# A change to a kernel

A Trainium2 kernel in raw Bass. Each change is traced through the code before it is run; then its result is given, and at the end why.

## The kernel

This version passes the check below. Parts that the changes do not touch are left out, as marked.

~~~python
from contextlib import ExitStack
import numpy as np
import concourse.bass as bass
from concourse import mybir
ALU = mybir.AluOpType
ACT = mybir.ActivationFunctionType
AX = mybir.AxisListType
F32 = mybir.dt.float32
F16 = mybir.dt.float16
I32 = mybir.dt.int32
P = 128
EXPONENT = 0x7F800000
LN_EPS = 1e-5
RMS_EPS = float(np.finfo(np.float32).eps)
OUT_NORM_EPS = 1e-6
TINY = 1e-30
X_SCALE = 2.0 ** 11
W_SCALE = 2.0 ** 15
QKV_SCALE = 2.0 ** 6
SCORE_SCALE = 2.0 ** -20
def macaron_kernel(nc, x, qkv_w, qkv_norm_w, proj_w, proj_norm_w, norm_w, s, w1, w2, w3, out):
    B, T, D = x.shape
    H = w1.shape[0]
    HEADS = s.shape[0]
    HD = D // HEADS
    TT = T // P
    KT = D // P
    HT = H // P
    HG = P // HD
    GROUPS = HEADS // HG
    QKV_T = 3 * D // P
    PROJ_T = D // P
    QK_SCALE = float(HD) ** -0.5
    STAGES = 4
    FOURTHS = 4
    BUTTERFLIES = HT.bit_length() - 1
    assert (D, T, HG, QKV_T, PROJ_T, HT) == (512, 512, 4, 12, 4, 16)
    HID_SCALE = W_SCALE / D
    ctx = ExitStack()
    with ctx:
        def sb(name, shape, dt=F32):
            return ctx.enter_context(nc.sbuf_tensor(name, shape, dt))
        def sem(name):
            return ctx.enter_context(nc.semaphore(name))
# ... lines 45 to 63 left out
        at, offsets, start = {}, {}, 0
# ... lines 65 to 68 left out
        x1 = at["x1"].rearrange("p (t d) -> p t d", t=TT)
        x2 = at["x2"].rearrange("p (t d) -> p t d", t=TT)
# ... lines 71 to 73 left out
        BLOCKS = 3
# ... lines 75 to 81 left out
        parts_dram = nc.dram_tensor("parts_dram", [2, 2, P, 2, T], F16, kind="Internal").ap()
        x1_dram = nc.dram_tensor("x1_dram", [2, P, TT, D], F32, kind="Internal").ap()
        x2_dram = nc.dram_tensor("x2_dram", [2, P, TT, D], F32, kind="Internal").ap()
        res = work[:, offsets["qs"]:offsets["qs"] + TT * D].rearrange("p (t d) -> p t d", t=TT)
        def values(buffer):
            return buffer.rearrange("p t d -> p (t d)").bitcast(F16).rearrange("p (t g a e) -> p t g a e", t=TT, g=GROUPS, a=2)
# ... lines 88 to 98 left out
        w_parts = [hid[:, 0], hid[:, 1]] + [cent[:, b].bitcast(F16).rearrange("p (a d) -> p a d", a=2) for b in (1, 2)]
        keep = ([wqkv[:].rearrange("p k d -> p (k d)")[:, 2 * T * i:2 * T * (i + 1)] for i in range(6)]
                + [wproj[:].rearrange("p k d -> p (k d)")[:, 2 * T * i:2 * T * (i + 1)] for i in range(2)]
                + [at["x1"].bitcast(F16)[:, 2 * T * i:2 * T * (i + 1)] for i in range(4)]
                + [work[:, first + KT * H + T * i:first + KT * H + T * (i + 1)].bitcast(F16) for i in range(2)])
        first_hid = [v.rearrange("p (a t) -> p a t", a=2) for v in keep] + [hid[:, 0], hid[:, 1]]
        ident = sb("ident", [P, P])
        ident16 = sb("ident16", [P, P], F16)
# ... lines 107 to 130 left out
        o_scale = sb("o_scale", [P, 1])
        proj_scale = sb("proj_scale", [P, 1])
        stat = sb("stat", [P, 2 * TT, 6])
        mean = sb("mean", [P, TT])
        ms = sb("ms", [P, 3, 2 * TT])
# ... lines 136 to 138 left out
        def bank(name):
            return ctx.enter_context(nc.psum_tensor(name, [P, 512], F32))
        g_bank, l_bank = bank("g_bank"), bank("l_bank")
        d_bank = [bank(f"d_bank{t}") for t in range(TT)]
        a_bank = [bank("a_bank0"), bank("a_bank1")]
        had_bank = [g_bank, l_bank]
        a_bank16 = [b[:].bitcast(F16).rearrange("p (a k t) -> p a k t", a=2, k=KT) for b in a_bank]
        x_loaded, y_stored = sem("x_loaded"), sem("y_stored")
        g_ready, l_ready, d_ready = sem("g_ready"), sem("l_ready"), sem("d_ready")
        d_step = sem("d_step")
        gate_ready, hfull_ready = sem("gate_ready"), sem("hfull_ready")
        hi_ready, lo_ready = sem("hi_ready"), sem("lo_ready")
        res_done = sem("res_done")
        a_ready = [sem("a_ready0"), sem("a_ready1")]
        a_free = [sem("a_free0"), sem("a_free1")]
        ln_stats, ln_small, ln_veps, ln_rstd = sem("ln_stats"), sem("ln_small"), sem("ln_veps"), sem("ln_rstd")
        ln_cent, ln_norm = sem("ln_cent"), sem("ln_norm")
        ln_hi, ln_lo = sem("ln_hi"), sem("ln_lo")
        flipped = [sem("flipped0"), sem("flipped1")]
        q_hi, q_lo, q_dec = sem("q_hi"), sem("q_lo"), sem("q_dec")
        q_stored, k_stored = sem("q_stored"), sem("k_stored")
        q_moved, k_moved = sem("q_moved"), sem("k_moved")
        x1_stored, x1_back, x2_stored, x2_back = sem("x1_stored"), sem("x1_back"), sem("x2_stored"), sem("x2_back")
        k_hi, k_lo, kd_hi, kd_lo = sem("k_hi"), sem("k_lo"), sem("kd_hi"), sem("kd_lo")
        sc_hi, sc_lo = sem("sc_hi"), sem("sc_lo")
        o_stats, o_scaled, o_small = sem("o_stats"), sem("o_scaled"), sem("o_small")
        state_done = sem("state_done")
        rows_loaded, x_next_loaded = sem("rows_loaded"), sem("x_next_loaded")
        w_loaded = [sem(f"w_loaded{b}") for b in range(STAGES)]
        w2_loaded = [sem(f"w2_loaded{t}") for t in range(KT)]
        qst_loaded = sem("qst_loaded")
        wst_loaded = [sem(f"wst_loaded{q}") for q in range(FOURTHS)]
        pool_const, dve_const, act_const = sem("pool_const"), sem("dve_const"), sem("act_const")
        pool_chain, dve_chain = sem("pool_chain"), sem("dve_chain")
        w_ss, w_sc = sem("w_ss"), sem("w_sc")
        w_hi, w_lo = sem("w_hi"), sem("w_lo")
        w_turned = [sem(f"w_turned{b}") for b in range(4)]
        w2_ss, w2_but, w2_tops, w2_all, w2_f = sem("w2_ss"), sem("w2_but"), sem("w2_tops"), sem("w2_all"), sem("w2_f")
        w2_had, w2_hi, w2_lo = sem("w2_had"), sem("w2_hi"), sem("w2_lo")
        q_sum, q_all, q_scales, q_scaled, q_tern = (sem("q_sum"), sem("q_all"), sem("q_scales"), sem("q_scaled"),
                                                    sem("q_tern"))
        decay_numbers, decay_rates, decay_exp = sem("decay_numbers"), sem("decay_rates"), sem("decay_exp")
        decay_top, decay_fit = sem("decay_top"), sem("decay_fit")
        def feed_forward(i, which, slots, base=0):
            steps = [("begin", i)]
            for j in range(HT):
                steps += [("gate", j)] + slots.get(base + 3 * j, []) + [("lin", j)] + slots.get(base + 3 * j + 1, [])
                if j:
                    steps += [("down", j - 1)]
                steps += [("low", j)] + slots.get(base + 3 * j + 2, [])
            return steps + [("down", HT - 1)] + [("resid", (which, t)) for t in range(TT)]
        def turned_steps(which):
            pre = [("stat", which)] + [("prep", (which, t)) for t in range(3)]
            tr0 = [("turn", (which, 0)), ("prep", (which, 3)), ("turn", (which, 1))]
            tr1 = [("turn", (which, 2)), ("turn", (which, 3))]
            return pre, tr0, tr1
        def norm_steps(which):
            pre = [("stat", which), ("prep", (which, 0))]
            tr0 = [("split", (which, 0)), ("prep", (which, 1)), ("split", (which, 1)), ("prep", (which, 2))]
            tr1 = [("split", (which, 2)), ("prep", (which, 3)), ("split", (which, 3))]
            return pre, tr0, tr1
        def add(slots, at, steps):
            slots.setdefault(at, []).extend(steps)
        def attention_slots(slots, b, period, lead):
            for g in range(GROUPS):
                add(slots, b - lead, [("q", g)])
                add(slots, b - lead + 1, [("qlow", g), ("k", g)])
                add(slots, b - lead + 2, [("klow", g)])
                if g == 0:
                    add(slots, b - 3, [("v", 0), ("v", 1)])
                    add(slots, b - 2, [("v", 2), ("v", 3)])
                add(slots, b - 1, [("kturn", g)])
                add(slots, b, [("score", (g, 0))])
                add(slots, b + 1, [("kv", g), ("score", (g, 1)), ("state", g)])
                for c in range(TT):
                    add(slots, b + 2 + c, [("pv", (g, c))] + ([("score", (g, c + 2))] if c < TT - 2 else []))
                end = b + 2 + TT
                b += period
            add(slots, end + 1, [("ostat", 0), ("ostat", 1)])
            add(slots, end + 2, [("ostat", 2), ("ostat", 3)])
            pre, tr0, tr1 = norm_steps("o")
            add(slots, end + 3, pre)
            add(slots, end + 4, tr0)
            add(slots, end + 5, tr1 + [("fetch", 0)])
            add(slots, end + 7, [("proj", 0), ("proj", 1)])
            add(slots, end + 8, [("proj", 2), ("proj", 3), ("keep", 0)])
            return end + 8
        def norm_slots(slots, at, which, gap=2):
            steps = norm_steps(which)
            for i in range(3):
                add(slots, at + gap * i, steps[i])
        def first_slots():
            slots = {}
            norm_slots(slots, 0, "qkv", 1)
            add(slots, 3, [("early", 0)])
            attention_slots(slots, 8, 8, 4)
            norm_slots(slots, 13, "third")
            return slots
        def middle_slots(last):
            slots = {}
            norm_slots(slots, 0, "ffn2")
            norm_slots(slots, 6, "qkv")
            at = attention_slots(slots, 18, 14, 6)
            add(slots, at - 2, [("back", 0)])
            if last:
                norm_slots(slots, at + 2, "ffn2x")
                norm_slots(slots, at + 8, "qkv7")
            else:
                norm_slots(slots, at + 4, "ffn1")
            return slots
        def last_slots():
            slots = {}
            at = attention_slots(slots, 4, 8, 4)
            add(slots, at - 2, [("back", 0)])
            norm_slots(slots, at + 1, "ffn2", 1)
            assert at + 3 <= 3 * HT - 2
            return slots
        SCALED = [slice(0, 1), slice(1, 2)] + [slice(j, j + 2) for j in range(2, HT, 2)]
        def scaled(j):
            return 1 + next(n for n, js in enumerate(SCALED) if j < js.stop)
        W2_SUMS, Q_SUMS = (0, 1, 3, 4, 6, 7, 9, 10), (4, 8, 11, 14)
        def first_steps():
            pre, tr0, tr1 = turned_steps("ffn1")
            steps = [("begin", 0), ("wsum", 0), ("wscale", 0), pre[0], ("wprep", 0), ("wprep", 1)]
            steps += pre[1:] + [("wsum", 1)] + tr0 + tr1 + [("wscale", 1), ("wprep", 2), ("wprep", 3)]
            steps += [("wsum", 2), ("wsum", 3), ("wscale", 2)]
            flies = [(t, st) for t in range(KT) for st in range(BUTTERFLIES)]
            n_pre, n_tr0, n_tr1 = norm_steps("next")
            for j in range(HT):
                steps += [("gate", j)]
                if j < HT - 2:
                    steps += [("wprep", 2 * j + 4)]
                if j < HT - 4:
                    steps += [("wsum", j + 4)]
                steps += [("lin", j)]
                if j < HT - 2:
                    steps += [("wprep", 2 * j + 5)]
                if j < HT - 4 and j % 2:
                    steps += [("wscale", (j + 5) // 2)]
                if j in W2_SUMS:
# ... lines 279 to 301 left out
            for j in range(HT):
                steps += [("down", j)] + slots.get(j, [])
            return steps + [("resid", ("ffn1", t)) for t in range(TT)]
        FIRST = first_steps()
        WITH_FIRST_ATTENTION = feed_forward(0, "ffn1", first_slots())
        MIDDLE = feed_forward(0, "ffn1", middle_slots(False)) + feed_forward(1, "ffn2", middle_slots(False), 3 * HT)
        LAST_MIDDLE = feed_forward(0, "ffn1", middle_slots(True)) + feed_forward(1, "ffn2", middle_slots(True), 3 * HT)
        WITH_LAST_ATTENTION = feed_forward(0, "ffn2", last_slots())
        LAST = feed_forward(0, "ffn2", {10: [("back", 0)]})
        def bank_use(step, arg):
            if step == "turn":
                return arg[1] % 2, 2
            if step == "v":
                return arg % 2, 2
            if step == "proj":
                return arg % 2, 1
            if step in ("w2turn", "qturn"):
                return arg % 2, 1
            if step == "pv":
                return (1, 1) if arg[1] == 0 else None
            return {"q": (0, 1), "k": (0, 1), "score": (0, 1), "kturn": (1, 1), "kv": (1, 1)}.get(step)
        def count_uses(steps):
            fills, copies, uses, before = [0, 0], [0, 0], {}, {}
            for step, arg in steps:
                before[step, arg] = tuple(copies)
                use = bank_use(step, arg)
                if use:
                    uses[step, arg] = (use[0], fills[use[0]])
                    fills[use[0]] += 1
                    copies[use[0]] += use[1]
                elif step == "pv":
                    uses[step, arg] = uses["pv", (arg[0], 0)]
            return uses, before, tuple(fills), tuple(copies)
        USES = {id(x): count_uses(x)
                for x in (FIRST, WITH_FIRST_ATTENTION, MIDDLE, LAST_MIDDLE, WITH_LAST_ATTENTION, LAST)}
        class FeedForward:
            def __init__(self, n, which, batch, x):
                self.n, self.which, self.batch, self.x, self.source = n, which, batch, x, None
        class Place:
            def __init__(self, steps, fills, copies, norms, ffns, attn=0):
                self.steps, self.ffns, self.attn, self.fills, self.copies = steps, ffns, attn, fills, copies
                self.uses, self.before, self.all_fills, self.all_copies = USES[id(steps)]
# ... lines 344 to 356 left out
            def filled(self, step, arg):
                b, n = self.uses[step, arg]
                return b, self.fills[b] + (n + 1)
            def copied(self, step, arg, b):
                return self.copies[b] + self.before[step, arg][b]
            def after(self):
                return ([a + n for a, n in zip(self.fills, self.all_fills)],
                        [a + n for a, n in zip(self.copies, self.all_copies)])
        def known_zero(v):
            return isinstance(v, int) and v <= 0
        PLAN = [(FIRST, 0, (("ffn1", 0, xt),)), (WITH_FIRST_ATTENTION, 0, (("ffn1", 1, xt),))]
# ... lines 368 to 370 left out
        def program(eng, run):
            counts, n = ([0, 0], [0, 0]), 0
            norms = dict.fromkeys(("all", "ln", "ffn1", "qkv", "o", "ffn2"), 0)
            for steps, attn, ffns in PLAN:
                ffns = [FeedForward(n + i, *f) for i, f in enumerate(ffns)]
                n += len(ffns)
                place = Place(steps, *counts, norms, ffns, attn)
                run(place)
                counts = place.after()
        def norm_source(which):
            return {"ffn1": xin, "next": x_next, "third": x1, "qkv": x1, "qkv7": x1}.get(which, x2)
        def norm_target(steps, which):
            return {"ffn2": xt, "ffn2x": yt, "third": yt, "qkv": zt, "qkv7": zt, "o": zt}.get(which, xt if steps is FIRST else yt)
        def flips(m, t):
            return 16 * (2 * (m - 1) + t // 2 + 1)
        def hidden(place, j):
            return first_hid[j] if place.steps is FIRST else hid[:, j % 2]
        block = ctx.enter_context(nc.Block())
        @block.sync
        def _(sp):
            def load_chunk(j):
                for m, mat in enumerate((w1, w3)):
                    sp.dma_start(stage[:, j % STAGES, m, :], mat[P * j:P * (j + 1), :]).then_inc(w_loaded[j % STAGES], 16)
            def quarter(q):
                src = qkv_w[q * D:(q + 1) * D, :] if q < 3 else proj_w
                return src.rearrange("(c p) d -> p c d", p=P)
            def load_half(q, half):
                rows_h = slice(2 * half, 2 * half + 2)
                sp.dma_start(qst[:, rows_h, :], quarter(q)[:, rows_h, :]).then_inc(qst_loaded, 16)
            def load_w2(t, half):
                cols = slice(half * H // 2, (half + 1) * H // 2)
                sp.dma_start(w2n[:, t, cols], w2[P * t:P * (t + 1), cols]).then_inc(w2_loaded[t], 16)
# ... lines 403 to 410 left out
            for c in range(HT):
# ... lines 412 to 420 left out
                if c in q_loads:
                    q, half = q_loads[c]
                    if q and half == 0:
                        sp.wait_ge(q_sum, q)
                    load_half(q, half)
                if c == 12:
                    sp.dma_start(x_next, x[1].rearrange("(t p) d -> p t d", p=P)).then_inc(x_next_loaded, 16)
                if c == HT - 1:
                    for dst, src in ((qnw_row, qkv_norm_w), (nw_row, norm_w), (pw_row, proj_norm_w), (s_row, s)):
                        sp.dma_start(dst[:], src.rearrange("(a n) -> a n", a=1).partition_broadcast(P)).then_inc(rows_loaded, 16)
            sp.wait_ge(w2_had, HT)
            for q in range(FOURTHS):
                sp.dma_start(wst[:, 4 * q:4 * q + 4, :], quarter(q)).then_inc(wst_loaded[q], 16)
            x_tiles = x.rearrange("b (t p) d -> (b t) p d", p=P)
            out_tiles = out.rearrange("b (t p) d -> (b t) p d", p=P)
            def run(place):
                for step, arg in place.steps:
                    if step == "begin":
                        f = place.ffns[arg]
                    elif step == "resid" and arg == ("ffn1", TT - 1):
                        sp.wait_ge(res_done, TT * (f.n + 1))
                        if f.batch >= 2:
                            sp.wait_ge(x1_back, 16 * (f.batch - 1))
                        sp.dma_start(x1_dram[f.batch % 2], x1).then_inc(x1_stored, 16)
                        if f.batch < B - 1:
                            sp.dma_start(xin[:], x_tiles[bass.ds((f.batch + 1) * TT, TT)].rearrange("t p d -> p t d")
                                         ).then_inc(x_loaded, 16)
                    elif step == "resid" and place.steps is LAST:
                        t = arg[1]
                        sp.wait_ge(res_done, TT * f.n + t + 1)
                        sp.dma_start(out_tiles[f.batch * TT + t], res[:, t, :]).then_inc(y_stored, 16)
                    elif step == "resid" and arg == ("ffn2", TT - 1):
                        sp.wait_ge(res_done, TT * (f.n + 1))
                        sp.dma_start(out_tiles[bass.ds(f.batch * TT, TT)].rearrange("t p d -> p t d"), res).then_inc(y_stored, 16)
                    elif step == "early":
                        sp.wait_ge(ln_norm, TT * (place.norm["qkv"] + 1))
                        sp.wait_ge(x1_stored, 16)
                        sp.dma_start(x1, x[2].rearrange("(t p) d -> p t d", p=P)).then_inc(x_next_loaded, 16)
                    elif step == "fetch":
                        sp.wait_ge(ln_norm, TT * (place.norm["o"] + 1))
                        sp.wait_ge(x1_stored, 16 * (place.attn + 1))
                        sp.dma_start(x2, x1_dram[place.attn % 2]).then_inc(x1_back, 16)
                    elif step == "keep":
                        for t in (TT - 2, TT - 1):
                            b, _ = place.filled("proj", t)
                            sp.wait_ge(a_free[b], place.copied("proj", t, b) + 1)
                        if place.attn >= 2:
                            sp.wait_ge(x2_back, 16 * (place.attn - 1))
                        sp.dma_start(x2_dram[place.attn % 2], x2).then_inc(x2_stored, 16)
                    elif step == "back":
                        if place.steps is not LAST:
                            b, fill = place.filled("score", (GROUPS - 1, TT - 1))
                            sp.wait_ge(a_ready[b], fill)
                        batch = place.ffns[-1].batch
                        if batch:
                            sp.wait_ge(y_stored, 16 * batch)
                        sp.wait_ge(x2_stored, 16 * (batch + 1))
                        sp.dma_start(res, x2_dram[batch % 2]).then_inc(x2_back, 16)
                    elif step == "qlow":
                        ag = place.attn * GROUPS + arg
                        sp.wait_ge(q_lo, ag + 1)
                        if ag >= 2:
                            sp.wait_ge(q_moved, 16 * BLOCKS * (ag - 1))
                        sp.dma_start(parts_dram[ag % 2, 0], q_parts[:]).then_inc(q_stored, 16)
                    elif step == "klow":
                        g = arg
                        ag = place.attn * GROUPS + g
                        sp.wait_ge(k_lo, ag + 1)
                        if ag >= 2:
                            sp.wait_ge(k_moved, 16 * BLOCKS * (ag - 1))
                        sp.dma_start(parts_dram[ag % 2, 1], k_parts[:]).then_inc(k_stored, 16)
                        if g:
                            b, fill = place.filled("score", (g - 1, TT - 1))
                            sp.wait_ge(a_ready[b], fill)
                        elif place.attn >= 2:
                            sp.wait_ge(y_stored, 16 * (place.attn - 1))
                        sp.wait_ge(q_stored, 16 * (ag + 1))
                        for i, part in enumerate((0, 1, 0)):
                            sp.dma_start(qs[HD * i:HD * (i + 1)],
                                         parts_dram[ag % 2, 0, :, part].rearrange("(h p) t -> p h t", h=HG)).then_inc(q_moved, 16)
                        sp.wait_ge(k_stored, 16 * (ag + 1))
                        for i, part in enumerate((0, 0, 1)):
                            sp.dma_start(ks[HD * i:HD * (i + 1)],
                                         parts_dram[ag % 2, 1, :, part].rearrange("(h p) t -> p h t", h=HG)).then_inc(k_moved, 16)
                    elif step == "split":
                        which, t = arg
                        m = place.norm[which]
                        sp.wait_ge(ln_lo, TT * (m - 1) + (t + 1))
                        sp.dma_start_transpose(norm_target(place.steps, which)[:, :, :, P * t:P * (t + 1)].rearrange("p a k t -> p (a k) t"),
                                               halves[:, t % 2].rearrange("p a d -> p (a d)")).then_inc(flipped[t % 2], 16)
            program(sp, run)
            sp.wait_ge(y_stored, 16 * (B - 1 + TT))
        @block.gpsimd
        def _(pool):
            chain = [0]
            def link(ins):
                chain[0] += 1
                ins.then_inc(pool_chain, 1)
                pool.wait_ge(pool_chain, chain[0])
            link(nc.gpsimd.memset(ident[:], 0.0))
            nc.gpsimd.affine_select(out=ident[:], in_=ident[:], pattern=[[-1, P]], compare_op=ALU.not_equal, fill=1.0,
                                    base=0, channel_multiplier=1).then_inc(pool_const, 1)
            nc.gpsimd.memset(half[:], -0.5).then_inc(pool_const, 1)
            nc.gpsimd.iota(junk[:, 2 * P:3 * P].bitcast(I32), [[0, P]], base=0, channel_multiplier=1).then_inc(pool_const, 1)
            nc.gpsimd.iota(junk[:, 3 * P:4 * P].bitcast(I32), [[1, P]], base=0, channel_multiplier=0).then_inc(pool_const, 1)
            pool.wait_ge(pool_const, 4)
            def run(place):
                for step, arg in place.steps:
                    if step == "stat":
                        m = place.norm[arg]
                        pool.wait_ge(ln_veps, m + 1)
                        if not known_zero(m):
                            pool.wait_ge(ln_norm, TT * m)
                        nc.gpsimd.tensor_tensor(rstd[:], veps[:], half[:], ALU.pow).then_inc(ln_rstd, 1)
                    elif step == "q":
                        ag = place.attn * GROUPS + arg
                        if arg:
                            b, fill = place.filled("pv", (arg - 1, 0))
# ... lines 539 to 543 left out
                    elif step == "fly":
                        t, st = arg
                        src, dst = (w2n[:, t, :], w2p) if st % 2 == 0 else (w2p, w2n[:, t, :])
                        if st == 0:
                            pool.wait_ge(w2_loaded[t], 32)
# ... lines 549 to 556 left out
                        if st < BUTTERFLIES - 1:
                            link(ins)
                        else:
                            ins.then_inc(w2_but, 1)
                    elif step == "wtop":
# ... lines 562 to 580 left out
        def _(act):
# ... lines 582 to 585 left out
            def sum_squares(v, out, done):
                act.wait_ge(*squares[-1])
                nc.scalar.activation(junk[:], v, ACT.Square, accum_out=out).then_inc(done, 1)
                squares.append((done, 1 + sum(1 for d, _ in squares if d is done)))
            def run(place):
                for step, arg in place.steps:
# ... lines 592 to 624 left out
                    elif step == "decay":
                        act.wait_ge(decay_rates, 3)
                        act.wait_ge(ln_norm, 2 * TT)
                        for h in range(HEADS):
                            ins = nc.scalar.activation(mask[:, h, :], junk[:, 0:P], ACT.Exp, scale=s_row[:, h:h + 1])
# ... lines 630 to 664 left out
                    elif step == "prep" and not (place.steps is FIRST and arg[0] == "ffn1"):
                        which, t = arg
                        m = place.norm[which]
                        act.wait_ge(ln_norm, TT * m + (t + 1))
                        if not known_zero(flips(m, t) - 16):
                            act.wait_ge(flipped[t % 2], flips(m, t) - 16)
# ... lines 671 to 706 left out
                    elif step == "v":
# ... lines 708 to 710 left out
                        if t == 0 and place.attn:
                            act.wait_ge(x2_stored, 16 * place.attn)
                            act.wait_ge(ln_norm, TT * (place.ffn2 + 1))
                        nc.scalar.mul(values(x2)[:, t, :, 0, :],
                                      a_bank[b][:].rearrange("p (g e) -> p g e", g=GROUPS), QKV_SCALE / X_SCALE).then_inc(a_free[b], 1)
# ... lines 716 to 733 left out
        def _(dve):
            chain = [0]
            def link(ins):
                chain[0] += 1
                ins.then_inc(dve_chain, 1)
                dve.wait_ge(dve_chain, chain[0])
            def power(out, in_, flip):
                if flip:
                    return nc.vector.tensor_scalar(out.bitcast(I32), in_.bitcast(I32), EXPONENT, EXPONENT,
                                                   ALU.bitwise_and, ALU.bitwise_xor)
                return nc.vector.tensor_scalar(out.bitcast(I32), in_.bitcast(I32), EXPONENT, None, ALU.bitwise_and)
            def inverse_norm(out, ss):
                link(nc.vector.tensor_scalar(out.bitcast(I32), ss.bitcast(I32), 24, None, ALU.logical_shift_right))
                return nc.vector.tensor_scalar(out.bitcast(I32), out.bitcast(I32), -float(1 << 23), float(189 << 23),
                                               ALU.mult, ALU.add)
# ... lines 749 to 761 left out
            def run(place):
                a = place.attn
                for step, arg in place.steps:
# ... lines 765 to 838 left out
                    elif step == "qprep":
# ... lines 840 to 842 left out
                        else:
                            dve.wait_ge(flipped[0], flips(place.norm["next"], 2))
                        for r in (2 * arg, 2 * arg + 1):
                            dve.wait_ge(q_scaled, r + 1)
# ... lines 847 to 863 left out
                    elif step == "resid":
# ... lines 865 to 867 left out
                        if t == 0:
                            if which == "ffn1":
                                dve.wait_ge(x_loaded, 16 * (f.batch + 1))
                                if f.batch:
                                    dve.wait_ge(x1_stored, 16 * f.batch)
                            else:
                                dve.wait_ge(x2_back, 16 * (f.batch + 1))
                        nc.vector.scalar_tensor_tensor(out=dst[:, t, :], in0=d_bank[t][:], scalar=ffn_unscale[:],
                                                       in1=src[:, t, :], op0=ALU.mult, op1=ALU.add).then_inc(res_done, 1)
                    elif step == "stat" and arg != "o":
                        m, m_ln = place.norm[arg], place.stats[arg]
                        src = norm_source(arg)
                        if arg == "ffn1":
                            dve.wait_ge(x_loaded, 16 * (0 if place.steps is FIRST else place.attn + 2) + 16)
                        elif arg in ("next", "third"):
                            dve.wait_ge(x_next_loaded, 16 if arg == "next" else 32)
                        elif arg in ("qkv", "qkv7"):
                            dve.wait_ge(res_done, TT * n)
# ... lines 886 to 888 left out
                        for t in range(TT):
                            nc.vector.bn_stats(stat[:, t, :], src[:, t, :]).then_inc(ln_stats, 1)
                        dve.wait_ge(ln_stats, TT * (m_ln + 1))
                        even, odd = stat[:, 0:TT, 1], stat[:, 0:TT, 4]
                        nc.vector.tensor_tensor(mean[:], even, odd, ALU.add).then_inc(ln_small, 1)
                        nc.vector.tensor_tensor(ms[:, 0, 0:TT], even, odd, ALU.subtract).then_inc(ln_small, 1)
                        nc.vector.tensor_tensor(ms[:, 1, 0:TT], stat[:, 0:TT, 2], stat[:, 0:TT, 5], ALU.add).then_inc(ln_small, 1)
                        base = 5 * m_ln
                        dve.wait_ge(ln_small, base + 2)
# ... lines 898 to 908 left out
                    elif step == "ostat":
                        t = arg
                        src = x2
                        dve.wait_ge(a_free[1], place.copied(step, arg, 1))
                        nc.vector.bn_stats(stat[:, t, :], src[:, t, :]).then_inc(o_stats, 1)
                        nc.vector.tensor_tensor(src[:, t, :], src[:, t, :], nw_row[:], ALU.mult).then_inc(o_scaled, 1)
                        dve.wait_ge(o_scaled, TT * a + (t + 1))
                        nc.vector.bn_stats(stat[:, TT + t, :], src[:, t, :]).then_inc(o_stats, 1)
                    elif step == "stat":
                        m = place.norm[arg]
# ... lines 919 to 922 left out
                        nc.vector.tensor_tensor(ms[:, 1, :], odd, odd, ALU.mult).then_inc(o_small, 1)
                        nc.vector.tensor_tensor(ms[:, 2, :], stat[:, :, 2], stat[:, :, 5], ALU.add).then_inc(o_small, 1)
                        dve.wait_ge(o_small, base + 2)
                        nc.vector.tensor_tensor(ms[:, 0, :], ms[:, 0, :], ms[:, 1, :], ALU.add).then_inc(o_small, 1)
# ... lines 927 to 936 left out
                    elif step == "prep":
# ... lines 938 to 947 left out
                        if which in ("qkv", "qkv7"):
                            nc.vector.scalar_tensor_tensor(out=to, in0=src, scalar=mean[:, t:t + 1], in1=qnw_row[:],
                                                           op0=ALU.subtract, op1=ALU.mult).then_inc(ln_cent, 1)
                            dve.wait_ge(ln_cent, TT * (B - 1 if which == "qkv7" else a) + (t + 1))
                            ins = nc.vector.tensor_scalar(to, to, rstd[:, t:t + 1], None, ALU.mult)
                        elif which == "o":
                            ins = nc.vector.scalar_tensor_tensor(out=to, in0=src, scalar=rstd[:, t:t + 1],
                                                                 in1=pw_row[:], op0=ALU.mult, op1=ALU.mult)
                        else:
                            ins = nc.vector.tensor_scalar(to, src, mean[:, t:t + 1], rstd[:, t:t + 1],
                                                          ALU.subtract, ALU.mult)
                        ins.then_inc(ln_norm, 1)
                    elif step == "turn":
                        which, t = arg
# ... lines 962 to 991 left out
                    elif step == "v":
# ... lines 993 to 995 left out
                        dve.wait_ge(a_free[b], place.copied(step, arg, b) + 1)
                        v = values(x2)[:, t]
                        nc.vector.scalar_tensor_tensor(out=v[:, :, 1, :], in0=a_bank[b][:].rearrange("p (g e) -> p g e", g=GROUPS),
                                                       scalar=QKV_SCALE / X_SCALE, in1=v[:, :, 0, :], op0=ALU.mult,
# ... lines 1000 to 1028 left out
                    elif step == "kv":
                        g = arg
                        b, fill = place.filled(step, arg)
                        dve.wait_ge(a_ready[b], fill)
                        nc.vector.tensor_tensor(state, a_bank[b][:, 0:(TT - 1) * P].rearrange("p (c e) -> p c e", c=TT - 1),
                                                diag[:].rearrange("p (a e) -> p a e", a=1).to_broadcast([P, TT - 1, P]),
                                                ALU.mult).then_inc(a_free[b], 1)
                    elif step == "state":
                        g = arg
                        ag = a * GROUPS + g
                        b, _ = place.filled("kv", g)
                        dve.wait_ge(a_free[b], place.copied("kv", g, b) + 1)
                        for c in range(1, TT - 1):
                            if c > 1:
                                dve.wait_ge(state_done, (TT - 2) * ag + (c - 1))
                            nc.vector.scalar_tensor_tensor(out=state[:, c, :], in0=state[:, c - 1, :], scalar=lam_T[:, g:g + 1],
                                                           in1=state[:, c, :], op0=ALU.mult, op1=ALU.add).then_inc(state_done, 1)
                    elif step == "proj":
                        t = arg
                        b, fill = place.filled(step, arg)
                        dve.wait_ge(a_ready[b], fill)
                        dve.wait_ge(x1_back, 16 * (a + 1))
                        nc.vector.scalar_tensor_tensor(out=x2[:, t, :], in0=a_bank[b][:],
                                                       scalar=proj_scale[:], in1=x2[:, t, :], op0=ALU.mult,
                                                       op1=ALU.add).then_inc(a_free[b], 1)
            program(dve, run)
        @block.tensor
        def _(pe):
            pe.wait_ge(pool_const, 1)
            pe.wait_ge(act_const, 1)
            def take(place, step, arg):
                b, _ = place.uses[step, arg]
                free = place.copied(step, arg, b)
                if not known_zero(free):
                    pe.wait_ge(a_free[b], free)
                return b
            def landed(place, step, arg, b):
                free = place.copied(step, arg, b)
                if not known_zero(free):
                    pe.wait_ge(a_free[b], free)
            def run(place):
                for step, arg in place.steps:
                    if step == "begin":
                        f = place.ffns[arg]
                        n = f.n
# ... lines 1074 to 1080 left out
                    elif step == "w2had":
# ... lines 1082 to 1085 left out
                        if j >= 2:
                            pe.wait_ge(w2_lo, j - 1)
                        else:
                            pe.wait_ge((gate_ready, hfull_ready)[j], HT)
                        nc.tensor.matmul(had_bank[j % 2][:], hadamard[:], w2c[j % 2], start=True, stop=True).then_inc(w2_had, 1)
                    elif step in ("gate", "lin"):
                        j = arg
                        src = f.x
                        wt, dst, done = (w1t, g_bank, g_ready) if step == "gate" else (w3t, l_bank, l_ready)
                        if step == "gate" and j == 0:
                            if place.steps is FIRST:
                                for b in range(2):
                                    landed(place, step, arg, b)
                            else:
                                for t in (2, 3):
                                    pe.wait_ge(flipped[t % 2], flips(f.source, t))
                        if place.steps is FIRST:
                            tile = 2 * j + (step == "lin")
                            pe.wait_ge(w_turned[tile % 4], 16 * (tile // 4 + 1))
                        if not known_zero(n * HT + j):
                            pe.wait_ge(gate_ready if step == "gate" else hfull_ready, n * HT + j)
                        for k in range(KT):
                            for wp, xp in ((0, 0), (0, 1), (1, 0)):
                                ins = nc.tensor.matmul(dst[:], wt[:, wp, k, P * j:P * (j + 1)], src[:, xp, k, :],
                                                       start=(k == 0 and wp == xp), stop=(k == KT - 1 and wp == 1))
                        ins.then_inc(done, 1)
                    elif step == "down":
# ... lines 1113 to 1127 left out
                    elif step == "turn":
                        which, t = arg
                        m = place.norm[which]
                        b = take(place, step, arg)
                        pe.wait_ge(ln_norm, TT * m + (t + 1))
                        for k in range(KT):
                            ins = nc.tensor.transpose(a_bank[b][:, P * k:P * (k + 1)], cent[:, t % 3, P * k:P * (k + 1)], ident[:])
# ... lines 1135 to 1151 left out
                    elif step in ("q", "k"):
                        g = arg
                        b = take(place, step, arg)
                        if step == "q" and g == 0:
                            for t in (2, 3):
                                pe.wait_ge(flipped[t % 2], flips(place.qkv, t))
                        src = zt
                        col = "qk".index(step) * D + P * g
# ... lines 1160 to 1170 left out
                    elif step == "score":
                        g, c = arg
                        b = take(place, step, arg)
                        if c == 0:
                            pe.wait_ge(q_moved, 16 * BLOCKS * (place.attn * GROUPS + (g + 1)))
                            pe.wait_ge(k_moved, 16 * BLOCKS * (place.attn * GROUPS + (g + 1)))
                        for h in range(HG):
                            ins = nc.tensor.matmul(a_bank[b][:, P * h:P * (h + 1)], ks[0:BLOCKS * HD, h, P * c:P * (c + 1)],
                                                   qs[0:BLOCKS * HD, h, P * c:P * (c + 1)], start=True, stop=True)
                        ins.then_inc(a_ready[b], 1)
                    elif step == "kv":
                        g = arg
                        b = take(place, step, arg)
                        pe.wait_ge(kd_lo, place.attn * GROUPS + (g + 1))
                        if g == 0:
                            pe.wait_ge(a_free[1 - b], place.copied("v", TT - 2, 1 - b) + 2)
# ... lines 1187 to 1192 left out
                    elif step == "pv":
                        g, c = arg
                        b = place.uses[step, arg][0]
                        if c == 0:
                            take(place, step, arg)
                        pe.wait_ge(sc_lo, TT * (place.attn * GROUPS + g) + (c + 1))
                        if c:
                            if c == 1:
                                pe.wait_ge(q_dec, place.attn * GROUPS + (g + 1))
                            if c >= 2:
                                pe.wait_ge(state_done, (TT - 2) * (place.attn * GROUPS + g) + (c - 1))
                            nc.tensor.matmul(a_bank[b][:, P * c:P * (c + 1)], qdec[:, P * c:P * (c + 1)], state[:, c - 1, :],
                                             start=False, stop=False, skip_group_check=True)
# ... lines 1206 to 1214 left out
                    elif step == "proj":
                        t = arg
                        b = take(place, step, arg)
                        pe.wait_ge(flipped[t % 2], flips(place.norm["o"], t))
                        src = zt
                        for k in range(KT):
# ... lines 1221 to 1225 left out
_INS = ["L0_attn_x", "L0_attn_qkv_w", "L0_attn_qkv_norm_w", "L0_attn_proj_w", "L0_attn_proj_norm_w", "L0_attn_norm_w",
        "L0_attn_s", "L0_ffn_W1", "L0_ffn_W2", "L0_ffn_W3"]
def kernel(**inputs):
# ... lines 1229 to 1234 left out
    for name in _INS:
        a = _np.ascontiguousarray(inputs[name])
        arrays[f"in_{name}_dram"] = a
        args.append(nc.dram_tensor(f"in_{name}_dram", a.shape, _mybir.dt.from_np(a.dtype), kind="ExternalInput").ap())
    args.append(nc.dram_tensor("out_0_dram", inputs["L0_attn_x"].shape, _mybir.dt.float32, kind="ExternalOutput").ap())
# ... lines 1240 to 1242 left out
~~~

## The check

Each version is built for the chip and then run in the instruction-level simulator with its race detector on. The run must end, and the outputs must be finite and agree with the reference within bounds. A version can fail by a data race, a semaphore race, a deadlock, NaN or inf, wrong values, a read of memory that it has not written, or a refusal by the build. The simulator fills memory that was never written with NaN and refuses most reads of bytes that still belong to an earlier tile.

## Change 1, to the kernel above

~~~diff
--- before.py
+++ after.py
@@ -158,7 +158,8 @@
         q_hi, q_lo, q_dec = sem("q_hi"), sem("q_lo"), sem("q_dec")
         q_stored, k_stored = sem("q_stored"), sem("k_stored")
         q_moved, k_moved = sem("q_moved"), sem("k_moved")
-        x1_stored, x1_back, x2_stored, x2_back = sem("x1_stored"), sem("x1_back"), sem("x2_stored"), sem("x2_back")
+        x1_stored, x2_stored, x2_back = sem("x1_stored"), sem("x2_stored"), sem("x2_back")
+        x1_back = [sem(f"x1_back{t}") for t in range(TT)]
         k_hi, k_lo, kd_hi, kd_lo = sem("k_hi"), sem("k_lo"), sem("kd_hi"), sem("kd_lo")
         sc_hi, sc_lo = sem("sc_hi"), sem("sc_lo")
         o_stats, o_scaled, o_small = sem("o_stats"), sem("o_scaled"), sem("o_small")
@@ -216,42 +217,52 @@
                 b += period
             add(slots, end + 1, [("ostat", 0), ("ostat", 1)])
             add(slots, end + 2, [("ostat", 2), ("ostat", 3)])
-            pre, tr0, tr1 = norm_steps("o")
-            add(slots, end + 3, pre)
-            add(slots, end + 4, tr0)
-            add(slots, end + 5, tr1 + [("fetch", 0)])
-            add(slots, end + 7, [("proj", 0), ("proj", 1)])
-            add(slots, end + 8, [("proj", 2), ("proj", 3), ("keep", 0)])
-            return end + 8
-        def norm_slots(slots, at, which, gap=2):
-            steps = norm_steps(which)
-            for i in range(3):
-                add(slots, at + gap * i, steps[i])
+            return end + 3
+        def norm_slots(slots, at, which):
+            add(slots, at, [("stat", which)])
+            add(slots, at + 1, [("prep", (which, 0))])
+            for t in range(1, TT):
+                add(slots, at + t + 1, [("split", (which, t - 1)), ("prep", (which, t))])
+            add(slots, at + TT + 1, [("split", (which, TT - 1))])
+            return at + TT + 2
+        def packed_norm_slots(slots, at, which):
+            for i, steps in enumerate(norm_steps(which)):
+                add(slots, at + i, steps)
+            return at + 3
         def first_slots():
             slots = {}
-            norm_slots(slots, 0, "qkv", 1)
+            packed_norm_slots(slots, 0, "qkv")
             add(slots, 3, [("early", 0)])
-            attention_slots(slots, 8, 8, 4)
-            norm_slots(slots, 13, "third")
+            at = attention_slots(slots, 8, 8, 4)
+            norm_slots(slots, 19, "third")
+            at = packed_norm_slots(slots, at, "o")
+            add(slots, at + 1, [("proj", 0), ("proj", 1)])
+            add(slots, at + 2, [("proj", 2), ("proj", 3), ("keep", 0)])
             return slots
         def middle_slots(last):
             slots = {}
-            norm_slots(slots, 0, "ffn2")
-            norm_slots(slots, 6, "qkv")
-            at = attention_slots(slots, 18, 14, 6)
-            add(slots, at - 2, [("back", 0)])
+            at = norm_slots(slots, 0, "ffn2")
+            at = norm_slots(slots, at, "qkv")
+            at = attention_slots(slots, at + 8, 11, 6)
+            add(slots, at, [("back", 0)])
+            at = norm_slots(slots, at, "o")
+            for t in range(TT):
+                add(slots, at + 2 + t, [("proj", t)])
+            add(slots, at + 2 + TT, [("keep", 0)])
+            at = norm_slots(slots, at + 3 + TT, "ffn2x" if last else "ffn1")
             if last:
-                norm_slots(slots, at + 2, "ffn2x")
-                norm_slots(slots, at + 8, "qkv7")
-            else:
-                norm_slots(slots, at + 4, "ffn1")
+                at = norm_slots(slots, at, "qkv7")
+            assert at + 4 <= 6 * HT
             return slots
         def last_slots():
             slots = {}
             at = attention_slots(slots, 4, 8, 4)
-            add(slots, at - 2, [("back", 0)])
-            norm_slots(slots, at + 1, "ffn2", 1)
-            assert at + 3 <= 3 * HT - 2
+            add(slots, at, [("back", 0)])
+            at = packed_norm_slots(slots, at, "o")
+            add(slots, at + 1, [("proj", 0), ("proj", 1)])
+            add(slots, at + 2, [("proj", 2), ("proj", 3), ("keep", 0)])
+            at = packed_norm_slots(slots, at + 3, "ffn2")
+            assert at + 1 <= 3 * HT
             return slots
         SCALED = [slice(0, 1), slice(1, 2)] + [slice(j, j + 2) for j in range(2, HT, 2)]
         def scaled(j):
@@ -440,7 +451,8 @@
                     elif step == "resid" and arg == ("ffn1", TT - 1):
                         sp.wait_ge(res_done, TT * (f.n + 1))
                         if f.batch >= 2:
-                            sp.wait_ge(x1_back, 16 * (f.batch - 1))
+                            for t in range(TT):
+                                sp.wait_ge(x1_back[t], 16 * (f.batch - 1))
                         sp.dma_start(x1_dram[f.batch % 2], x1).then_inc(x1_stored, 16)
                         if f.batch < B - 1:
                             sp.dma_start(xin[:], x_tiles[bass.ds((f.batch + 1) * TT, TT)].rearrange("t p d -> p t d")
@@ -456,10 +468,6 @@
                         sp.wait_ge(ln_norm, TT * (place.norm["qkv"] + 1))
                         sp.wait_ge(x1_stored, 16)
                         sp.dma_start(x1, x[2].rearrange("(t p) d -> p t d", p=P)).then_inc(x_next_loaded, 16)
-                    elif step == "fetch":
-                        sp.wait_ge(ln_norm, TT * (place.norm["o"] + 1))
-                        sp.wait_ge(x1_stored, 16 * (place.attn + 1))
-                        sp.dma_start(x2, x1_dram[place.attn % 2]).then_inc(x1_back, 16)
                     elif step == "keep":
                         for t in (TT - 2, TT - 1):
                             b, _ = place.filled("proj", t)
@@ -508,6 +516,10 @@
                         sp.wait_ge(ln_lo, TT * (m - 1) + (t + 1))
                         sp.dma_start_transpose(norm_target(place.steps, which)[:, :, :, P * t:P * (t + 1)].rearrange("p a k t -> p (a k) t"),
                                                halves[:, t % 2].rearrange("p a d -> p (a d)")).then_inc(flipped[t % 2], 16)
+                        if which == "o" and place.steps is not WITH_LAST_ATTENTION:
+                            if t == 0:
+                                sp.wait_ge(x1_stored, 16 * (place.attn + 1))
+                            sp.dma_start(x2[:, t, :], x1_dram[place.attn % 2, :, t, :]).then_inc(x1_back[t], 16)
             program(sp, run)
             sp.wait_ge(y_stored, 16 * (B - 1 + TT))
         @block.gpsimd
@@ -1047,9 +1059,11 @@
                         t = arg
                         b, fill = place.filled(step, arg)
                         dve.wait_ge(a_ready[b], fill)
-                        dve.wait_ge(x1_back, 16 * (a + 1))
+                        added = x1 if place.steps is WITH_LAST_ATTENTION else x2
+                        if added is x2:
+                            dve.wait_ge(x1_back[t], 16 * (a + 1))
                         nc.vector.scalar_tensor_tensor(out=x2[:, t, :], in0=a_bank[b][:],
-                                                       scalar=proj_scale[:], in1=x2[:, t, :], op0=ALU.mult,
+                                                       scalar=proj_scale[:], in1=added[:, t, :], op0=ALU.mult,
                                                        op1=ALU.add).then_inc(a_free[b], 1)
             program(dve, run)
         @block.tensor
~~~

### Trace

1. The hunks, in order.
 - Semaphores: `x1_back` becomes a list of four, one per token tile.
 - Schedule: `attention_slots` stops after the `ostat` steps and returns `end + 3`. `norm_slots` spreads one tile per slot, and `packed_norm_slots` keeps three slots. `first_slots`, `middle_slots` and `last_slots` place `o`, `proj` and `keep` themselves, the last two also `back`. The middle period goes from 14 to 11.
 - SP, ffn1 `resid`: waits on all four `x1_back[t]`.
 - SP: `fetch` is removed, together with its waits on `ln_norm` and `x1_stored`.
 - SP, `split`: after the transpose of an `o` tile it loads `x2[:, t, :]` from `x1_dram`, except in WITH_LAST_ATTENTION.
 - DVE, `proj`: adds `x1` in WITH_LAST_ATTENTION, otherwise `x2` after `x1_back[t]`.

2. Flattened norm order. The old `norm_steps` gave stat, prep 0, split 0, prep 1, split 1, prep 2, split 2, prep 3, split 3. The new `norm_slots` puts stat at s, prep 0 at s+1, (split 0, prep 1) at s+2, and so on to split 3 at s+5. The order is the same. The reuse of `halves` (`flipped[t % 2], flips(m, t) - 16`) still has split 1 ahead of prep 3. Line 3 of the check is the order of norms per place: first: qkv, third, o. Middle: ffn2, qkv, o, ffn1. Last middle: ffn2, qkv, o, ffn2x, qkv7. With last: o, ffn2. None of these changes, so counters kept per norm keep their meaning, although `Place.__init__` is partly left out.

3. Middle slots. ffn2 stat 0, return 6; qkv stat 6, return 12; attention b = 20, 31, 42, 53 with lead 6. Group 0: q 14, k 15, klow 16, v 17 and 18, kturn 19, score 20, pv 22 to 25. Group 1: q 25, added after pv(0,3). Group 3: q 47, k 48, klow 49, kturn 52, score 53, pv 55 to 58. end = 59, ostat 60 and 61, return 62. `back` 62, o stat 62, splits 64 to 67, return 68. proj 70 to 73, keep 74, next stat 75, return 81. With qkv7 the return is 87, and 91 <= 96. No slot falls past 95.

4. Does q(3) at slot 47 cause a cycle across the ffn1 residual? Slot 47 follows `("low", 15)`; then come down 15, four resids, `begin` 1, gate 0, and slot 48 with qlow and k. SP blocks at resid on `res_done`, which needs PE's down 15. That down comes after q(3) on PE, and q(3) needs only bank 0, freed by earlier scores. qlow(3) and its `q_stored` follow SP's resid, and the printed waits of resid on DVE are `x_loaded` and `x1_stored` of an earlier batch. No printed wait points at a later step.

5. Banks at period 11. Bank 1 holds pv(g) until b+5; its next user is kturn(g+1) at b+10. Bank 0 takes score(g,3) at b+3 and q(g+1) at b+5. The first and last places already run period 8 with lead 4, where q(g+1) precedes pv(g,3). `count_uses` recomputes all counts from the lists, so `take` and `copied` follow the new positions.

6. First slots. qkv 0 to 2, early 3, b = 8, 16, 24, 32, end 38, ostat 39 and 40, return 41. third: stat 19, split 3 at 24. o 41 to 43, proj 45 and 46, keep 46. All are <= 47. third reads `x1` after `x_next_loaded` 32, which `early` supplies at slot 3, and it precedes the ffn1 resid that overwrites `x1`.
 Last slots: b = 4 to 28, end 34, return 37. back 37, o 37 to 39, proj 41 and 42, keep 42, ffn2 43 to 45, return 46; 47 <= 48 holds.

7. Per-tile fetch: does the DMA into `x2[:, t, :]` overtake a reader? SP first passes `sp.wait_ge(ln_lo, TT * (m - 1) + (t + 1))`. The low part of tile t follows `ln_norm` of tile t, and `prep` of o reads only tile t of `x2`. Both `bn_stats` and the scaling of every tile precede the o stat on DVE. V values in `x2` are read by kv and pv, whose results `ostat` awaits through `a_free[1]`. Tiles t+1 onward stay untouched while their preps read them. No reader of tile t is left.

8. Source of the fetch. At t = 0 SP waits `x1_stored, 16 * (place.attn + 1)`. For attention 0 that is 16, given after FIRST; for attention 1 it is 32, given at the ffn1 resid of the previous place. The SP sequencer holds the later tiles behind that same wait. The store of batch a+1 goes to the other half of `x1_dram`.

9. Reuse of `x1_dram`. Batch 2 waits each `x1_back[t] >= 16`: attention 0 fetched. Batch 3 waits 32. Batch B-1 waits 16*(B-2), supplied by attentions 0 to B-3. The missing fetch of attention B-1 is needed by no wait. Each tile has its own semaphore, and every wait is at the full total issued so far, so the Trainium skill's warning (DMA: Bandwidth & Descriptors) about two in-flight DMAs sharing one count is met. DVE waits `x1_back[t] >= 16 * (a + 1)`, the full total for attention a.

10. WITH_LAST_ATTENTION: does `x1` still hold batch B-1? Three of the PLAN lines are left out, so the assignment is inferred from the counts. qkv7 in the last middle place reads `x1` at slot 81, after `begin` 1, behind `res_done`; it prepares the last attention, so `x1` holds that batch. Later writers of `x1` would be an ffn1 resid or `early`; WITH_LAST_ATTENTION is `feed_forward(0, "ffn2", ...)` with neither. Could attention scratch share its bytes? In a middle place `x1` is written around slot 48 and must survive group 3 and the o norm until the next place's qkv norm, so that scratch cannot overlap it. The concurrent store to `x1_dram` only reads. DVE has already waited on `res_done` for this data, so the read is ordered.

11. In that place, `proj` writes `x2[:, t]` with no DMA before it. The o prep of tile t read the same bytes; proj waits `a_ready`, which follows `flipped`, `ln_lo` and `ln_norm`. Both SBUF inputs before the change started at partition 0; `x1` does too, and in0 is in PSUM, so only one PSUM input is present, as the Trainium skill (PSUM — Partial Sum Buffer) demands.

12. `back` now runs before the o splits, and the removed `fetch` used to hold it behind `ln_norm`. What protects `res`? It starts at `offsets["qs"]` and covers 2048 fp32 = 8192 bytes. `qs` and `ks` as [P, 4, 512] in fp16 are 4096 bytes each, exactly that much if adjacent; the layout lines are left out. `back` waits for `a_ready` of score (3, 3), and matmuls finish in program order, so all score reads are done. If `res` covered `state` or `qdec`, pv could still be reading them. Against that, the next attention guards `qs` and `ks` with `y_stored` in klow(0). The explicit score wait fits the two-buffer layout. This stays a residual risk.

13. Could `back` stall SP ahead of the splits? For place a the batch is a-1: `y_stored` 16*(a-1) comes from the previous place and `x2_stored` 16*a from keep of attention a-1. In WITH_LAST_ATTENTION both come from earlier places. keep then waits `x2_back, 16 * (attn - 1)`, issued earlier still. No cycle.

14. ffn1 norm at slot 75 writes `yt`, whose ffn1 readers finished by slot 48. qkv7 writes `zt` from slot 83, after proj 3 at 73; its DVE prep follows `a_ready` of proj. In the last place ffn2 goes to `xt` while `yt` feeds the matmuls.

15. Weighing. No certain fault appears. The riskiest new access is the per-tile DMA into `x2[:, t, :]`, closed by the `ln_lo` wait of the same split. The direct read of `x1` is closed by the absence of any ffn1 resid or `early` in that place. What remains open is the extent of `res` in the earlier `back`, and the left-out counters. The forecast is that the version passes.

Verdict before the run: it passes the check (chance of passing: 84 in 100).

### Result

The version passed the check. It also gave the right result on a Trainium2 chip.

## Why change 1 passed

A near version failed with a semaphore race:

~~~text
SemaphoreRace: DVE (I-5439) waits for semaphore $133 x1_back >= 32, which can be met by SP (I-269) (incremented it to 32) and also by SP (I-272) (incremented it to 48): on hardware the wait may pass after either.
~~~

From that version to this one:

~~~diff
--- before.py
+++ after.py
@@ -159,5 +159,6 @@
         q_stored, k_stored = sem("q_stored"), sem("k_stored")
         q_moved, k_moved = sem("q_moved"), sem("k_moved")
-        x1_stored, x1_back, x2_stored, x2_back = sem("x1_stored"), sem("x1_back"), sem("x2_stored"), sem("x2_back")
+        x1_stored, x2_stored, x2_back = sem("x1_stored"), sem("x2_stored"), sem("x2_back")
+        x1_back = [sem(f"x1_back{t}") for t in range(TT)]
         k_hi, k_lo, kd_hi, kd_lo = sem("k_hi"), sem("k_lo"), sem("kd_hi"), sem("kd_lo")
         sc_hi, sc_lo = sem("sc_hi"), sem("sc_lo")
@@ -451,5 +452,6 @@
                         sp.wait_ge(res_done, TT * (f.n + 1))
                         if f.batch >= 2:
-                            sp.wait_ge(x1_back, 16 * TT * (f.batch - 1))
+                            for t in range(TT):
+                                sp.wait_ge(x1_back[t], 16 * (f.batch - 1))
                         sp.dma_start(x1_dram[f.batch % 2], x1).then_inc(x1_stored, 16)
                         if f.batch < B - 1:
@@ -518,5 +520,5 @@
                             if t == 0:
                                 sp.wait_ge(x1_stored, 16 * (place.attn + 1))
-                            sp.dma_start(x2[:, t, :], x1_dram[place.attn % 2, :, t, :]).then_inc(x1_back, 16)
+                            sp.dma_start(x2[:, t, :], x1_dram[place.attn % 2, :, t, :]).then_inc(x1_back[t], 16)
             program(sp, run)
             sp.wait_ge(y_stored, 16 * (B - 1 + TT))
@@ -1060,5 +1062,5 @@
                         added = x1 if place.steps is WITH_LAST_ATTENTION else x2
                         if added is x2:
-                            dve.wait_ge(x1_back, 16 * (TT * a + t + 1))
+                            dve.wait_ge(x1_back[t], 16 * (a + 1))
                         nc.vector.scalar_tensor_tensor(out=x2[:, t, :], in0=a_bank[b][:],
                                                        scalar=proj_scale[:], in1=added[:, t, :], op0=ALU.mult,
~~~

The easiest place to break was the split of one `x1_dram` load into four, one per token tile, while `proj` still consumes the tiles one by one. The near version put all four on one semaphore and let DVE wait for `16 * (TT * a + t + 1)`. For a = 0, t = 1 that is 32. The message says this value can be met by the SP increment to 32 or by the one to 48; the latter likely belongs to tile 2's load. The Trainium skill (DMA: Bandwidth & Descriptors) gives the chip's side: each DMA is counted in up to 16 parts that finish independently, completion is not FIFO per issuing engine, and two DMAs in flight on one semaphore can fill each other's count.

Here `.then_inc(x1_back[t], 16)` and `dve.wait_ge(x1_back[t], 16 * (a + 1))` leave one load per semaphore in flight. The next load of the same tile is issued only after the next attention's `ln_lo` wait for that tile. That follows this `proj` on DVE, judging by DVE's program order and the unprinted `ln_lo` producer. The SP wait before the `x1_dram` store now checks all four tiles. The deciding rule comes from the message and the skill page; the code meets it.

The trace in hindsight. Step 9 decided it: it names one semaphore per tile, waits at full totals, and the warning about DMAs in flight on a shared count. The near version failed on exactly that. Steps 7 and 8 close the order around the new loads, though step 7 rests on left-out lines for the `ln_lo` producer, the `src` of the `o` prep and the readers of V. Step 10 infers the batch from a partly unprinted PLAN, and step 2 leans on the unprinted `Place.__init__`. The pass shows no race or wrong value from the early `back` load that step 12 left open, nor from the unprinted counters; the right result on the chip agrees, but the layout of `res` stays unprinted.

To carry over. When one DMA is split into several whose consumers wait for each piece in turn, check for each wait that every increment of its semaphore that it does not count is ordered after the wait or after the increments that it counts; one semaphore per piece, waited on at the full total issued so far, meets this here.
